# A change to a kernel

A Trainium2 kernel in raw Bass. Each change is traced through the code before it is run; then its result is given, and at the end why.

## The inputs

The reference program's inputs, by name, type and shape:

~~~text
L0_attn_x: float32 [16, 256, 256]
L0_attn_w_q_down: float32 [192, 256]
L0_attn_q_norm_w: float32 [192]
L0_attn_w_q_nope: float32 [2048, 192]
L0_attn_w_q_rope: float32 [1024, 192]
L0_attn_w_kv_down: float32 [64, 256]
L0_attn_kv_norm_w: float32 [64]
L0_attn_w_k_nope: float32 [2048, 64]
L0_attn_w_v_up: float32 [2048, 64]
L0_attn_w_k_rope: float32 [64, 256]
L0_attn_w_o: float32 [256, 2048]
L0_ffn_up_kernel: float32 [256, 1024]
L0_ffn_up_bias: float32 [1024]
L0_ffn_down_kernel: float32 [1024, 256]
L0_ffn_down_bias: float32 [256]
~~~

## The kernel

This version passes the check below. Parts that the changes do not touch are left out, as marked.

~~~python
import math
from contextlib import ExitStack
import concourse.bass as bass
from concourse import mybir
F32, F16, BF16, I32 = mybir.dt.float32, mybir.dt.float16, mybir.dt.bfloat16, mybir.dt.int32
ALU, ACT, AX = mybir.AluOpType, mybir.ActivationFunctionType, mybir.AxisListType
P = 128
B, S, HID = 16, 256, 256
NH, NOPE, ROPE, VD = 16, 128, 64, 128
QC, KVC, FF = 192, 64, 1024
HD = KVC + ROPE
QT = S // P
CT = HID // P
QB = QC - P
QUAD = 4
NQ = NH // QUAD
PAIRS = NH // 2
FT = FF // P
BLOCK = 32
DOWN = QC + KVC + ROPE
SCALE = (NOPE + ROPE) ** -0.5
LN_EPS, RMS_EPS = 1e-5, 1e-6
UP = 64.0
# ... lines 24 to 27 left out
SLOTS = [
    ([("OT", 0), ("ln1", 0)], [("QT", 6)]),
    ([("QT", 7), ("ln1x", 0)], [("OT", 1)]),
    ([("xT", 0)], []),
    ([("OT", 2)], [("D", 0)]),
    ([("D", 1)], [("OT", 3), ("scale", 0)]),
    ([], [("scale", 1), ("projA", 0)]),
    ([("KT", 0)], [("proj", 0)]),
# ... lines 36 to 39 left out
    ([("Q", 4), ("split", 0)], [("QT", 2), ("up", 2), ("gelu", 1)]),
    ([("up", 3), ("Q", 5), ("split", 1)], [("QT", 3), ("gelu", 2)]),
    ([("Q", 6), ("split", 2), ("gelu", 3)], [("QT", 4), ("split", 3)]),
    ([("Q", 7)], [("downA", 0), ("down", 0)]),
    ([("QT", 5)], []),
# ... lines 45 to 68 stand in the diff
FRONT_TASKS = ("ln1", "ln1x", "xT", "D", "scale", "KT", "cT", "Q", "QT")
BACK_TASKS = ("OT", "projA", "proj", "ln2", "x2T", "up", "gelu", "split", "downA", "down")
# ... lines 71 to 78 stand in the diff
    def __init__(self, const, pair=None):
        self.const, self.pair, self.parity = const, pair, const % 2
    def plus(self, d):
        return Batch(self.const + d, self.pair)
    def at(self, per, extra):
        v = per * self.const + extra
        return v if self.pair is None else self.pair * (2 * per) + v
    def first(self):
        return self.pair is None and self.const == 0
    def real(self):
        return self.pair is not None or 0 <= self.const < B
def part(b, slot, i):
    if slot < 0:
        b, slot = b.plus(-1), NH - 1
    jobs = []
    if b.pair is None and b.const < 0:
        return jobs
    for j in SLOTS[slot][i]:
        n = b if j in OWN else b.plus(1) if j[0] in FRONT_TASKS else b.plus(-1)
# ... lines 98 to 103 stand in the diff
def preparations(b, slot, i):
    if slot < 0:
        b, slot = b.plus(-1), NH - 1
    return PREP_SLOTS[slot][i] if b.first() else []
def wait(eng, sem, value):
    if isinstance(value, int) and value <= 0:
        return
    eng.wait_ge(sem, value)
def build(nc, x, w_q_down, q_norm_w, w_q_nope, w_q_rope, w_kv_down, kv_norm_w, w_k_nope, w_v_up,
          w_k_rope, w_o, up_kernel, up_bias, down_kernel, down_bias, rope_table, out):
    ctx = ExitStack()
    with ctx:
        def sb(name, shape, dt=F32):
            return ctx.enter_context(nc.sbuf_tensor(name, shape, dt))
        def sem(name):
            return ctx.enter_context(nc.semaphore(name))
# ... lines 120 to 122 left out
        wdT = sb("wdT", [P, CT, DOWN])
        wa_hi = sb("wa_hi", [P, NH * HD], F16)
        wa_lo = sb("wa_lo", [P, NH * HD], F16)
        wb_hh = sb("wb_hh", [P, NH * HD], F16)
        wb_lo = sb("wb_lo", [QB, NH * HD], F16)
        n_hi = sb("n_hi", [P, PAIRS, HID], F16)
        n_lo = sb("n_lo", [P, PAIRS, HID], F16)
        up_q = sb("up_q", [P, CT, FF], BF16)
        dn_q = sb("dn_q", [P, FT, HID], BF16)
        ub = sb("ub", [P, FT])
# ... lines 133 to 174 left out
        gu = [sb(f"gu{i}", [P, 2, S]) for i in range(2)]
        gv = sb("gv", [P, 2, S])
# ... lines 177 to 182 left out
        def carve(at, n, dt=F32):
# ... lines 184 to 192 left out
        wf_a = carve(0, 2048).rearrange("p (h c) -> p h c", h=NH)
        wf_b = carve(2048, 2048).rearrange("p (h c) -> p h c", h=NH)
# ... lines 195 to 197 left out
        wo_n = sb("wo_n", [P, 2, CT, 4 * VD])
# ... lines 199 to 211 left out
        qn_a, qn_b = small[:, 16:17], small[0:QB, 17:18]
        qs_a, qs_b = small[:, 18:19], small[0:QB, 19:20]
        qr_a, qr_b = small[:, 20:21], small[0:QB, 21:22]
        kvn_c = small[:, 22:23]
        kvn_r = sb("kvn_r", [P, KVC])
# ... lines 217 to 219 left out
        ident_zeroed, ident_made, ident16_made = sem("ident_zeroed"), sem("ident_made"), sem("ident16_made")
        wd_loaded, wq_loaded, wv_loaded = sem("wd_loaded"), sem("wq_loaded"), sem("wv_loaded")
        wo_loaded = [sem(f"wo_loaded{i}") for i in range(2)]
        norms_loaded, vec_loaded, rope_loaded = sem("norms_loaded"), sem("vec_loaded"), sem("rope_loaded")
        up_loaded, dn_loaded = sem("up_loaded"), sem("dn_loaded")
        consts_set = sem("consts_set")
# ... lines 226 to 232 stand in the diff
        xf_loaded = sem("xf_loaded")
        xb_loaded = sem("xb_loaded")
        ln_stats = [sem("ln1_stats"), sem("ln2_stats")]
        ln_aggr = [sem("ln1_aggr"), sem("ln2_aggr")]
        ln_eps_added = [sem("ln1_eps_added"), sem("ln2_eps_added")]
        ln_rstd = [sem("ln1_rstd"), sem("ln2_rstd")]
        xn_ready, x2n_ready = sem("xn_ready"), sem("x2n_ready")
        front_filled, front_act, front_dve = sem("front_filled"), sem("front_act"), sem("front_dve")
        back_filled, back_act, back_dve = sem("back_filled"), sem("back_act"), sem("back_dve")
        rms_eps_added, rms_ready = sem("rms_eps_added"), sem("rms_ready")
        kr_parts, kr_ready = sem("kr_parts"), sem("kr_ready")
        latents_ready, c_hi_ready, c_ready = sem("latents_ready"), sem("c_hi_ready"), sem("c_ready")
        qr_parts, qtok_ready = sem("qr_parts"), sem("qtok_ready")
        logits_ready, max_found, bias_ready = sem("logits_ready"), sem("max_found"), sem("bias_ready")
        probs_ready, probsT_ready = sem("probs_ready"), sem("probsT_ready")
        pt_hi_ready, pt_lo_ready = sem("pt_hi_ready"), sem("pt_lo_ready")
        pv_done, rinv_ready, o_ready = sem("pv_done"), sem("rinv_ready"), sem("o_ready")
        x1_ready, x1b_ready = sem("x1_ready"), sem("x1b_ready")
        gv_ready, gw_ready, gz_ready, gt_ready, g_raw, g_hi_ready, g_ready = (
# ... lines 252 to 263 stand in the diff
            return prep_banks[i % 6] if i < early else b_bank
        def before(i):
            if i < early:
                return i - 6 if i >= 6 else None
            return i - 1 if i > early else early - 1 - (early - 1 - 5) % 6
        def prep_count(i):
            return sum(j[2] == prep[i][2] for j in prep[:i + 1])
        def prep_free(pe, i):
            if before(i) is not None:
                pe.wait_ge(prep_act if prep[before(i)][2] == "act" else prep_dve, prep_count(before(i)))
        def front_bank(n, j):
            return f_bank[(NF * n.parity + FRONT.index(j)) % 2]
        def free_front(pe, n, j):
            k = FRONT.index(j) - 2
# ... lines 278 to 280 left out
            old = FRONT[k]
            if old[0] in ACT_LAST:
                pe.wait_ge(front_act, m.at(NF, FRONT.index(old) + 1))
            else:
                pe.wait_ge(front_dve, m.at(NFD, FRONT_DVE.index(old) + 1))
        def free_back(pe, n, j):
            k = BACK.index(j) - 1
            m = n if k >= 0 else n.plus(-1)
            if m.pair is None and m.const < 0:
                pe.wait_ge(prep_act, prep_count(len(prep) - 1))
                return
            old = BACK[k]
            if old[0] in ACT_LAST:
                pe.wait_ge(back_act, m.at(NBA, BACK_ACT.index(old) + 1))
            else:
                pe.wait_ge(back_dve, m.at(NBD, BACK_DVE.index(old) + 1))
        def flat(a):
            return a.rearrange("p a b -> p (a b)")
        def blocks_of(a):
            return a.rearrange("p (n e) -> p n e", e=BLOCK)
# ... lines 301 to 306 stand in the diff
        outr = out.rearrange("b (t p) c -> b p t c", p=P)
        @block.sync
        def _(sp):
            def load_front(n):
                wait(sp, xn_ready, n.at(QT, 0))
# ... lines 312 to 316 left out
            def load_back(n):
                wait(sp, x1_ready, n.at(1, 0))
# ... lines 319 to 324 left out
            sp.dma_start(wd_n[0:QB, 1, :], w_q_down[P:QC, :]).then_inc(wd_loaded, 16)
            sp.dma_start(wd_n[QB:P, 1, :], w_kv_down).then_inc(wd_loaded, 16)
            load_front(Batch(0))
# ... lines 328 to 336 left out
            sp.wait_ge(prep_filled, prep_at["rb", 1] + 1)
            sp.dma_start(w_nat.rearrange("p (m f) -> p m f", m=CT),
                         up_kernel.rearrange("(m p) f -> p m f", p=P)).then_inc(up_loaded, 16)
            load_front(Batch(1))
            sp.wait_ge(prep_filled, prep_at["upT", 3] + 1)
            sp.dma_start(w_nat.rearrange("p (m d) -> p m d", m=FT),
                         down_kernel.rearrange("(m p) d -> p m d", p=P)).then_inc(dn_loaded, 16)
            for k in (2, 3):
                sp.wait_ge(prep_filled, prep_at["wo", 2 * k - 3] + 1)
# ... lines 346 to 351 left out
            iteration(Batch(1))
            with sp.Fori(0, B // 2 - 2) as pair:
                iteration(Batch(2, pair))
                iteration(Batch(3, pair))
            for b in range(B - 2, B + 1):
                iteration(Batch(b))
            sp.wait_ge(stored, 16 * B)
        @block.gpsimd
        def _(pool):
# ... lines 361 to 365 left out
                pool.memset(ap, v).then_inc(consts_set, 1)
            def maximum(k):
                pool.wait_ge(max_asked, k + 1)
                pool.partition_all_reduce(mx[:, 2 * k + 8:2 * k + 10], mx[:, 2 * k:2 * k + 2], P,
# ... lines 370 to 376 stand in the diff
                elif kind == "blocks":
                    pool.wait_ge(blocks_ready, k + 1)
                    pool.tensor_tensor(blocks_of(w_x), blocks_of(w_T), spread(blk[:, 2, :]),
                                       ALU.mult).then_inc(x_scaled, 1)
                    pool.wait_ge(sign_ready, k + 1)
                    pool.tensor_tensor(blocks_of(w_16[:]), blocks_of(w_16[:]), spread(blk[:, 3, :]),
                                       ALU.mult).then_inc(step_ready, 1)
# ... lines 384 to 390 left out
            def task(n, j):
                kind, k = j
                if kind == "ln1" or kind == "ln2":
                    if kind == "ln2":
# ... lines 395 to 397 left out
                        pool.tensor_tensor(x1b[:], x1[:], db[:].unsqueeze(1).to_broadcast([P, QT, HID]),
                                           ALU.add).then_inc(x1b_ready, 1)
                    ln(n, int(kind == "ln2"))
                elif kind == "D":
                    pool.wait_ge(front_act, n.at(NF, FRONT.index(j) + 1))
# ... lines 403 to 405 left out
                    r = raw[:, k, QC + KVC:DOWN]
                    pool.tensor_tensor(kr[:, 0, :], r, rope[:, k, 0, :], ALU.mult).then_inc(kr_parts, 1)
                    h = ROPE // 2
                    pool.tensor_tensor(kr[:, 1, 0:h], r[:, h:ROPE], rope[:, k, 1, 0:h],
                                       ALU.mult).then_inc(kr_parts, 1)
                    pool.tensor_tensor(kr[:, 1, h:ROPE], r[:, 0:h], rope[:, k, 1, h:ROPE],
                                       ALU.mult).then_inc(kr_parts, 1)
                    pool.wait_ge(kr_parts, n.at(3 * QT, 3 * k + 3))
                    pool.tensor_tensor(kt[:, k, KVC:HD], kr[:, 0, :], kr[:, 1, :],
                                       ALU.add).then_inc(kr_ready, 1)
                elif kind == "Q":
                    pool.wait_ge(front_act, n.at(NF, FRONT.index(j) + 1))
                    q, t, hf = qtok[k % 4][:, :, KVC:HD], k % 2, ROPE // 2
                    cos, sin = rope[:, t, 0, :], rope[:, t, 1, :]
                    pool.tensor_tensor(qr[k % 2][:, 0], q, cos.unsqueeze(1).to_broadcast([P, QUAD, ROPE]),
                                       ALU.mult).then_inc(qr_parts, 1)
                    pool.tensor_tensor(qr[k % 2][:, 1, :, 0:hf], q[:, :, hf:ROPE],
                                       sin[:, 0:hf].unsqueeze(1).to_broadcast([P, QUAD, hf]),
                                       ALU.mult).then_inc(qr_parts, 1)
                    pool.tensor_tensor(qr[k % 2][:, 1, :, hf:ROPE], q[:, :, 0:hf],
                                       sin[:, hf:ROPE].unsqueeze(1).to_broadcast([P, QUAD, hf]),
                                       ALU.mult).then_inc(qr_parts, 1)
# ... lines 428 to 437 stand in the diff
                    pool.wait_ge(gw_ready, n.at(4, k + 1))
                    pool.tensor_tensor(gz[:], gw[:], u, ALU.mult).then_inc(gz_ready, 1)
# ... lines 440 to 450 stand in the diff
                        for j in preparations(b, slot, i):
                            prep_task(j)
                        for n, j in part(b, slot, i):
                            task(n, j)
            pool.wait_ge(vec_loaded, 16 * 2)
            iteration(Batch(0))
            iteration(Batch(1))
            with pool.Fori(0, B // 2 - 2) as pair:
                iteration(Batch(2, pair))
                iteration(Batch(3, pair))
            for b in range(B - 2, B + 1):
                iteration(Batch(b))
        @block.scalar
        def _(act):
            act.dma_start(qn_a, q_norm_w[0:P].unsqueeze(1)).then_inc(norms_loaded, 16)
            act.dma_start(qn_b, q_norm_w[P:QC].unsqueeze(1)).then_inc(norms_loaded, 16)
            act.dma_start(kvn_r[:], kv_norm_w.unsqueeze(0).to_broadcast([P, KVC])).then_inc(norms_loaded, 16)
            act.dma_start(kvn_c[0:KVC], kv_norm_w.unsqueeze(1)).then_inc(norms_loaded, 16)
            act.dma_start(kvn_c[KVC:P], kv_norm_w.unsqueeze(1)).then_inc(norms_loaded, 16)
            act.dma_start(rope[:], rope_table.rearrange("(t p) w c -> p t w c", p=P)).then_inc(rope_loaded, 16)
            act.dma_start(ub_n[:], up_bias.rearrange("(f p) -> f p", p=P)).then_inc(vec_loaded, 16)
            act.dma_start(db[:], down_bias.unsqueeze(0).to_broadcast([P, HID])).then_inc(vec_loaded, 16)
            act.wait_ge(ident_made, 1)
# ... lines 474 to 483 stand in the diff
                    ins = act.activation(woT[:, k % 2].rearrange("p h c -> p (h c)"), src[:], ACT.Copy)
                elif kind == "n":
                    if k == 0:
                        act.wait_ge(norms_loaded, 16 * 5)
                    ins = act.activation(nf[:, 2 * k:2 * k + 2, :].rearrange("p j c -> p (j c)"), src[:],
                                         ACT.Copy, scale=kvn_c)
                elif kind in ("upT", "dnT"):
                    ins = act.activation(w_T[:, 512 * k:512 * (k + 1)], src[:], ACT.Copy)
                elif kind == "upB":
                    ins = act.activation(up_q[:, k, :], src[:].bitcast(BF16), ACT.Copy)
                else:
                    ins = act.activation(dn_q[:, 4 * k:4 * k + 4, :].rearrange("p f d -> p (f d)"),
                                         src[:].bitcast(BF16), ACT.Copy)
                ins.then_inc(prep_act, 1)
            def prep_task(j):
# ... lines 499 to 504 stand in the diff
                        act.wait_ge(prep_filled, prep_at["upB", CT - 1] + 1)
                    act.activation(w_16[:], w_T, ACT.Sign).then_inc(sign_ready, 1)
                    act.wait_ge(x_scaled, k + 1)
                    act.activation(w_x, w_x, ACT.Abs).then_inc(x_abs, 1)
            def task(n, j):
                kind, k = j
                if kind in ("xT", "D", "KT", "cT", "Q", "QT"):
                    src = front_bank(n, j)
                    act.wait_ge(front_filled, n.at(NF, FRONT.index(j) + 1))
                    if kind == "xT":
                        act.activation(xT[:], src[:].rearrange("p (m s) -> p m s", m=CT),
                                       ACT.Copy).then_inc(front_act, 1)
                    elif kind == "D":
                        act.activation(sq[:, k, 0:QC], src[:, 0:QC], ACT.Square, scale=QC ** -0.5,
                                       accum_out=ssq[:, k, 0:1])
                        act.activation(sq[:, k, QC:QC + KVC], src[:, QC:QC + KVC], ACT.Square, scale=KVC ** -0.5,
                                       accum_out=ssq[:, k, 1:2])
                        act.activation(raw[:, k, :], src[:, 0:DOWN], ACT.Copy).then_inc(front_act, 1)
                    elif kind == "KT":
                        act.activation(k_hi[n.parity][:], src[:, 0:S], ACT.Copy,
                                       scale=UP).then_inc(front_act, 1)
                    elif kind == "cT":
                        act.activation(ca_hi[:], src[:, 0:S], ACT.Copy, scale=UP)
                        act.activation(cb[0:QB, :], src[0:QB, S:2 * S], ACT.Copy,
                                       scale=UP).then_inc(front_act, 1)
                    elif kind == "Q":
                        act.activation(qtok[k % 4][:].rearrange("p h c -> p (h c)"), src[:],
                                       ACT.Copy).then_inc(front_act, 1)
                    else:
                        g, t = k // 2, k % 2
                        act.activation(q_hi[n.parity][:, QUAD * g:QUAD * g + QUAD, tok(t)],
                                       src[:].rearrange("p (h s) -> p h s", h=QUAD),
                                       ACT.Copy, scale=1.0 / UP).then_inc(front_act, 1)
                elif kind in ("OT", "x2T", "up"):
                    act.wait_ge(back_filled, n.at(NB_, BACK.index(j) + 1))
                    if kind == "OT":
                        t, half = k % 2, k // 2
                        act.activation(ot_hi[:, 4 * half:4 * half + 4, tok(t)],
                                       b_bank[:].rearrange("p (j s) -> p j s", j=4),
                                       ACT.Copy, scale=1.0 / PLIFT).then_inc(back_act, 1)
                    elif kind == "x2T":
                        act.activation(x2_hi[:], b_bank[:].rearrange("p (m s) -> p m s", m=CT), ACT.Copy,
                                       scale=UP).then_inc(back_act, 1)
                    else:
                        if k >= 2:
                            act.wait_ge(g_ready, n.at(4, k - 1))
                        for i in range(2):
                            last = act.activation(gu[k % 2][:, i, :], b_bank[:, S * i:S * (i + 1)],
# ... lines 553 to 558 stand in the diff
                    act.activation(gt[:], gz[:], ACT.Tanh, scale=GELU_C * GELU_A).then_inc(gt_ready, 1)
            def exps(n, h):
                act.wait_ge(bias_ready, n.at(NH, h + 1))
                wait(act, probsT_ready, n.at(NH, h - 1))
                for t in range(QT):
                    last = act.activation(pr[h % 2][:, t, :], l_bank[h % 2][:, S * t:S * (t + 1)], ACT.Exp,
                                          scale=inv_s, bias=ebias[:, h % 2, t:t + 1],
                                          accum_out=rsum[:, h, t:t + 1])
                last.then_inc(probs_ready, 1)
            def pt_high(n, h):
                act.wait_ge(probsT_ready, n.at(NH, h + 1))
                wait(act, pv_done, n.at(NH, h - 1))
                act.activation(pt_hi[h % 2][:].rearrange("p k s -> p (k s)"), t_bank[h % 2][:],
                               ACT.Copy, scale=PLIFT).then_inc(pt_hi_ready, 1)
            def split_high(g):
                cols = slice(512 * g, 512 * (g + 1))
                if g == 0:
                    act.wait_ge(w_scaled, 1)
                act.activation(wa_hi[:, cols], flat(wf_a)[:, cols], ACT.Copy, scale=s_w)
# ... lines 578 to 592 stand in the diff
                for n, j in part(b, slot, i):
                    task(n, j)
            def iteration(b):
                for slot in range(NH):
                    if head(b, slot - 1):
# ... lines 598 to 602 left out
            iteration(Batch(0))
            iteration(Batch(1))
            with act.Fori(0, B // 2 - 2) as pair:
                iteration(Batch(2, pair))
                iteration(Batch(3, pair))
            for b in range(B - 2, B + 1):
                iteration(Batch(b))
        @block.vector
        def _(dve):
            steps = [0]
            def step(ins):
                steps[0] += 1
                ins.then_inc(prep_step, 1)
                dve.wait_ge(prep_step, steps[0])
            def low(dst, src, high, factor):
                return dve.scalar_tensor_tensor(out=dst, in0=src, scalar=factor, in1=high, op0=ALU.mult,
                                                op1=ALU.subtract)
            def over_partitions(k):
                step(dve.tensor_scalar(mx[:, 2 * k:2 * k + 2], mx[:, 2 * k:2 * k + 2], 1e-30, None, ALU.max))
                dve.sem_inc(max_asked, 1)
# ... lines 623 to 626 left out
            def scale_of(m, s, inv, top):
                power(m)
                step(dve.reciprocal(s, m))
                step(dve.tensor_scalar(s, s, top, None, ALU.mult))
                step(dve.tensor_scalar(inv, m, 1.0 / top, None, ALU.mult))
            step(dve.memset(mx[:], 0.0))
            dve.wait_ge(wd_loaded, 16 * 4)
            step(dve.tensor_reduce(mx[0:ROPE, 0:1], wd_n[0:ROPE, 2, :], AX.X, ALU.max,
                                   apply_absolute_value=True))
            m, _m = over_partitions(0)
            scale_of(m, small[:, 32:33], inv_kr, 1.0)
# ... lines 638 to 667 stand in the diff
                m, m2 = over_partitions(1)
                step(dve.tensor_tensor(m, m, m2, ALU.max))
                scale_of(m, s_w, inv_s, WMAX)
                step(dve.tensor_scalar(inv_s, inv_s, 1.0 / UP, None, ALU.mult))
                dve.sem_inc(w_scaled, 1)
            def split_low(g):
                cols = slice(512 * g, 512 * (g + 1))
                dve.wait_ge(w_high, g + 1)
                low(wb_lo[:, cols], flat(wf_b)[0:QB, cols], wb_hh[0:QB, cols], s_w[0:QB])
# ... lines 677 to 683 stand in the diff
                        dve.wait_ge(step_ready, k)
                    step(dve.tensor_reduce(amax, blocks_of(w_T), AX.X, ALU.max, apply_absolute_value=True))
                    if k == 0:
                        step(dve.tensor_reduce(mx[:, 4:5], amax, AX.X, ALU.max))
                    step(dve.tensor_scalar(sc, amax, 1e-30, None, ALU.max))
                    power(sc)
                    step(dve.tensor_scalar(sc, sc, 0.25, None, ALU.mult))
                    step(dve.reciprocal(inv, sc))
                    step(dve.tensor_scalar(half, sc, 0.5, None, ALU.mult))
                    dve.sem_inc(blocks_ready, 1)
                elif kind == "levels":
                    if k % 3 == 0:
                        dve.wait_ge(x_abs, k // 3 + 1)
                        step(dve.tensor_scalar(w_c, w_x, 5.0, 2.0, ALU.is_ge, ALU.mult))
                        mids = (3.5, 2.5)
                    elif k % 3 == 1:
                        step(dve.tensor_scalar(w_c, w_c, 2.0, None, ALU.mult))
# ... lines 701 to 706 left out
                elif kind == "values":
                    dve.wait_ge(step_ready, k + 1)
                    dve.tensor_tensor(w_16[:], w_16[:], w_c, ALU.mult).then_inc(quantised, 1)
                elif kind == "bound":
                    dve.wait_ge(prep_act, prep_count(prep_at["ub", 0]))
                    step(dve.tensor_reduce(mx[:, 5:6], ub[:], AX.X, ALU.max, apply_absolute_value=True))
                    m, m2 = over_partitions(2)
                    step(dve.tensor_scalar(m, m, 2 * 1.5 * HID, None, ALU.mult))
# ... lines 715 to 718 left out
                elif kind == "nscale":
                    dve.wait_ge(prep_act, prep_count(prep_at["n", 3]))
# ... lines 721 to 727 left out
            def ln(n, which, src):
                for t in range(QT):
                    dve.bn_stats(st[:, which, t, :], src[:, t, :]).then_inc(ln_stats[which], 1)
# ... lines 731 to 734 left out
            def ln_apply(n, which, src, dst, ready):
                dve.wait_ge(ln_rstd[which], n.at(1, 1))
                for t in range(QT):
                    dve.tensor_scalar(dst[:, t, :], src[:, t, :], mv[:, which, t, 0:1],
                                      rstd[:, which, t:t + 1], ALU.subtract, ALU.mult).then_inc(ready, 1)
            def task(n, j):
# ... lines 741 to 746 left out
                elif kind in ("KT", "cT", "QT"):
                    dve.wait_ge(front_act, n.at(NF, FRONT.index(j) + 1))
                    src = front_bank(n, j)
                    if kind == "KT":
                        low(k_lo[n.parity][:], src[:, 0:S], k_hi[n.parity][:], UP).then_inc(front_dve, 1)
                    elif kind == "cT":
                        low(cb[QB:P, :], src[0:QB, S:2 * S], cb[0:QB, :], UP)
                        low(ca_lo[:], src[:, 0:S], ca_hi[:], UP).then_inc(front_dve, 1)
# ... lines 755 to 760 left out
                elif kind == "scale":
# ... lines 762 to 764 left out
                    dve.tensor_scalar(kt[:, k, 0:KVC], raw[:, k, QC:QC + KVC], rms[:, k, 1:2], None,
                                      ALU.mult).then_inc(latents_ready, 1)
                    dve.wait_ge(latents_ready, n.at(QT, k + 1))
                    dve.tensor_scalar(c_hi[n.parity][:, k, :], kt[:, k, 0:KVC], UP, None,
                                      ALU.mult).then_inc(c_hi_ready, 1)
# ... lines 770 to 772 left out
                elif kind == "OT":
                    t, half = k % 2, k // 2
                    dve.wait_ge(back_act, n.at(NBA, BACK_ACT.index(j) + 1))
                    hs = slice(4 * half, 4 * half + 4)
                    low(ot_lo[:, hs, tok(t)], b_bank[:].rearrange("p (j s) -> p j s", j=4),
                        ot_hi[:, hs, tok(t)], 1.0 / PLIFT).then_inc(back_dve, 1)
                elif kind == "proj":
                    dve.wait_ge(back_filled, n.at(NB_, BACK.index(j) + 1))
# ... lines 781 to 785 left out
                    dve.sem_inc(back_dve, 1)
# ... lines 787 to 789 left out
                elif kind == "x2T":
                    dve.wait_ge(back_act, n.at(NBA, BACK_ACT.index(j) + 1))
                    low(x2_lo[:], b_bank[:].rearrange("p (m s) -> p m s", m=CT), x2_hi[:],
                        UP).then_inc(back_dve, 1)
                elif kind == "split":
                    dve.wait_ge(gt_ready, n.at(4, k + 1))
                    dve.scalar_tensor_tensor(out=gt[:], in0=gt[:], scalar=1.0, in1=gu[k % 2][:],
                                             op0=ALU.add, op1=ALU.mult).then_inc(g_raw, 1)
                    dve.wait_ge(g_raw, n.at(4, k + 1))
                    dve.tensor_scalar(g_hi[:, 2 * k:2 * k + 2, :], gt[:], s_g, None,
                                      ALU.mult).then_inc(g_hi_ready, 1)
# ... lines 801 to 803 left out
                elif kind == "down":
                    dve.wait_ge(back_filled, n.at(NB_, BACK.index(j) + 1))
                    dve.wait_ge(x1b_ready, n.at(1, 1))
                    wait(dve, stored, n.at(16, 0))
                    dve.scalar_tensor_tensor(out=ob[:], in0=b_bank[:].rearrange("p (t c) -> p t c", t=QT),
                                             scalar=inv_g, in1=x1b[:], op0=ALU.mult,
                                             op1=ALU.add).then_inc(ob_ready, 1)
                    dve.wait_ge(ob_ready, n.at(1, 1))
                    dve.sem_inc(back_dve, 1)
            def maxes(n, h):
# ... lines 814 to 817 left out
                dve.tensor_scalar(ebias[:, h % 2, :], nmax[:, h % 2, :], inv_s, None, ALU.mult).then_inc(bias_ready, 1)
# ... lines 819 to 822 left out
            def normalise(n, g):
                hs = slice(QUAD * g, QUAD * g + QUAD)
                dve.wait_ge(pv_done, n.at(NH, QUAD * g + QUAD))
                if g == 0 and not n.first():
                    dve.wait_ge(back_filled, n.at(NB_, 4 - NB_))
                dve.reciprocal(rinv[:, hs, :], rsum[:, hs, :]).then_inc(rinv_ready, 1)
                dve.wait_ge(rinv_ready, n.at(NQ, g + 1))
                dve.tensor_tensor(otok[:, :, hs, :].rearrange("p t h c -> p h t c"),
# ... lines 831 to 845 stand in the diff
                for n, j in part(b, slot, i):
                    task(n, j)
            def iteration(b):
                for slot in range(NH):
# ... lines 850 to 858 left out
            iteration(Batch(0))
            iteration(Batch(1))
            with dve.Fori(0, B // 2 - 2) as pair:
                iteration(Batch(2, pair))
                iteration(Batch(3, pair))
            for b in range(B - 2, B + 1):
                iteration(Batch(b))
        @block.tensor
        def _(pe):
            def pairs(out_, terms):
                for i, (a, b) in enumerate(terms):
# ... lines 870 to 873 left out
            def prepare(kind, k):
                i = prep_at[kind, k]
                prep_free(pe, i)
                dst = prep_bank(i)
                if kind == "wd":
                    if k == 0:
                        pe.wait_ge(wd_loaded, 16 * 4)
                        pe.wait_ge(kr_scaled, 1)
# ... lines 882 to 884 left out
                elif kind in ("ma", "mb"):
                    pe.wait_ge(wq_loaded, 16 * 3)
                    rows, cols = (P, slice(0, P)) if kind == "ma" else (QB, slice(P, QC))
# ... lines 888 to 890 left out
                elif kind in ("ra", "rb"):
                    rows, cols = (P, slice(0, P)) if kind == "ra" else (QB, slice(P, QC))
# ... lines 893 to 904 left out
                elif kind == "n":
                    pe.wait_ge(prep_act, prep_count(prep_at["wo", 2 * k + 1]))
# ... lines 907 to 938 left out
                last.then_inc(prep_filled, 1)
            def job(n, j):
                kind, k = j
                if j in FRONT:
                    free_front(pe, n, j)
                    dst = front_bank(n, j)
# ... lines 945 to 962 left out
                    elif kind == "Q":
                        g, t = k // 2, k % 2
                        if k == 0:
                            pe.wait_ge(front_dve, n.at(NFD, FRONT_DVE.index(("cT", 0)) + 1))
                        if n.first() and t == 0:
                            pe.wait_ge(w_split, g + 1)
# ... lines 969 to 979 left out
                else:
# ... lines 981 to 984 left out
                    if kind == "OT":
                        t, half = k % 2, k // 2
                        if t == 0:
                            pe.wait_ge(o_ready, n.at(NQ, 2 * half + 2))
# ... lines 989 to 1017 left out
                    if kind not in ("projA", "downA"):
                        last.then_inc(back_filled, 1)
            def logits(n, h):
                if h % QUAD == 0:
                    pe.wait_ge(front_dve, n.at(NFD, FRONT_DVE.index(("QT", 2 * (h // QUAD) + 1)) + 1))
                wait(pe, probs_ready, n.at(NH, h - 1))
# ... lines 1024 to 1029 left out
            def transpose_probs(n, h):
                pe.wait_ge(probs_ready, n.at(NH, h + 1))
                wait(pe, pt_lo_ready, n.at(NH, h - 1))
# ... lines 1033 to 1037 left out
            def values(n, h):
# ... lines 1039 to 1041 left out
                if h % QUAD == 0:
                    wait(pe, o_ready, n.at(NQ, h // QUAD))
                p = n.parity
                for t in range(QT):
                    at = KVC * (2 * (h % QUAD) + t)
                    last = pairs(o_bank[:, at:at + KVC],
# ... lines 1048 to 1070 stand in the diff
                        values(*head(b, slot - 3))
                    if head(b, slot):
                        logits(*head(b, slot))
                    jobs(b, slot, 0)
# ... lines 1075 to 1077 left out
            iteration(Batch(0))
            iteration(Batch(1))
            with pe.Fori(0, B // 2 - 2) as pair:
                iteration(Batch(2, pair))
                iteration(Batch(3, pair))
            for b in range(B - 2, B + 1):
                iteration(Batch(b))
# ... lines 1085 to 1111 left out
~~~

## The check

Each version is built for the chip and then run in the instruction-level simulator with its race detector on. The run must end, and the outputs must be finite and agree with the reference within bounds. A version can fail by a data race, a semaphore race, a deadlock, NaN or inf, wrong values, a read of memory that it has not written, or a refusal by the build. The simulator fills memory that was never written with NaN and refuses most reads of bytes that still belong to an earlier tile.

## Change 1, to the kernel above

~~~diff
--- before.py
+++ after.py
@@ -45,24 +45,33 @@
 ]
 OWN = (("QT", 6), ("QT", 7))
 PREP_SLOTS = [
-    ([("upT", 0)], [("upT", 1)]),
-    ([("upT", 2)], [("upT", 3)]),
-    ([("blocks", 0), ("wo", 0)], [("abs", 0), ("wo", 1)]),
-    ([("n", 0)], [("wo", 2)]),
-    ([("wo", 3), ("levels", 0)], [("n", 1)]),
-    ([("wo", 4), ("levels", 1)], [("wo", 5)]),
-    ([("n", 2), ("levels", 2)], [("wo", 6)]),
-    ([("wo", 7), ("values", 0)], [("n", 3)]),
-    ([("upB", 0)], [("upB", 1), ("bound", 0)]),
-    ([("dnT", 0)], [("dnT", 1)]),
-    ([("dnT", 2)], [("dnT", 3)]),
-    ([("blocks", 1)], [("abs", 1), ("nscale", 0)]),
-    ([("levels", 3)], []),
-    ([("levels", 4)], []),
-    ([("levels", 5)], [("values", 1)]),
+    ([("values", 0)], [("upB", 0)]),
+    ([("upB", 1)], [("dnT", 0)]),
+    ([("dnT", 1)], [("dnT", 2)]),
+    ([("dnT", 3)], [("blocks", 1)]),
+    ([("wo", 0), ("abs", 1)], [("wo", 1)]),
+    ([("n", 0), ("levels", 3)], [("wo", 2)]),
+    ([("wo", 3)], [("n", 1), ("levels", 4)]),
+    ([("wo", 4)], [("wo", 5)]),
+    ([("n", 2), ("levels", 5)], [("wo", 6)]),
+    ([("wo", 7)], [("n", 3), ("values", 1)]),
     ([("dnB", 0)], [("dnB", 1)]),
+    ([("nscale", 0)], []),
+    ([("bound", 0)], []),
+    ([], []),
+    ([], []),
+    ([], []),
 ]
-PREP_ROLES = ("upT", "wo", "n", "upB", "dnT", "dnB")
+PROLOGUE = [
+    ("wd", 0), ("wd", 1), "front", "front", "front", "front", "front",
+    ("ma", 0), ("ma", 1), ("mb", 0), ("mb", 1), ("ra", 0), ("ra", 1), ("rb", 0), ("rb", 1),
+    "front", "front", ("ub", 0), "front", "front", ("wscale", 0),
+    ("upT", 0), ("upT", 1), ("upT", 2), ("upT", 3), ("wsplit", 0), ("wsplit", 1), ("blocks", 0),
+    ("abs", 0), "front", "front", ("wsplit", 2), "front", ("levels", 0), "front", ("wsplit", 3), "front",
+    "front", ("levels", 1), "front", "front", "front", ("levels", 2), "front", "front", "front", "front",
+    "front",
+]
+PREP_ROLES = ("wd", "ma", "mb", "ra", "rb", "ub", "upT", "wo", "n", "upB", "dnT", "dnB")
 FRONT = [j for s in SLOTS for part in s for j in part
          if j[0] in ("xT", "D", "KT", "cT", "Q", "QT") and j not in OWN] + list(OWN)
 BACK = [j for s in SLOTS for part in s for j in part if j[0] in ("OT", "proj", "x2T", "up", "down")]
@@ -71,8 +80,6 @@
 ACT_LAST = ("xT", "D", "Q", "up")
 FRONT_DVE = [j for j in FRONT if j[0] not in ACT_LAST]
 BACK_ACT = [j for j in BACK if j[0] not in ("proj", "down")]
-_front = [j for s in SLOTS for part in s for j in part if j[0] in FRONT_TASKS and j not in OWN]
-FIRST, THEN = _front[:_front.index(("KT", 0))], _front[_front.index(("KT", 0)):]
 BACK_DVE = [j for j in BACK if j[0] not in ACT_LAST]
 NF, NFD, NB_, NBA, NBD = len(FRONT), len(FRONT_DVE), len(BACK), len(BACK_ACT), len(BACK_DVE)
 class Batch:
@@ -98,6 +105,10 @@
         if n.real():
             jobs.append((n, j))
     return jobs
+def prologue():
+    front = iter([j for slot in SLOTS for part in slot for j in part
+                  if j[0] in FRONT_TASKS and j not in OWN])
+    return [(Batch(0), next(front)) if j == "front" else (None, j) for j in PROLOGUE]
 def head(b, h):
     n, h = (b, h) if h >= 0 else (b.plus(-1), h + NH)
     return (n, h) if n.real() else None
@@ -226,7 +237,8 @@
         prep_filled, prep_act, prep_dve = sem("prep_filled"), sem("prep_act"), sem("prep_dve")
         prep_step = sem("prep_step")
         max_asked, max_given = sem("max_asked"), sem("max_given")
-        kr_scaled, w_scaled, w_high, w_split = (sem(n) for n in ("kr_scaled", "w_scaled", "w_high", "w_split"))
+        kr_scaled, norms_scaled, w_scaled, w_high, w_split = (
+            sem(n) for n in ("kr_scaled", "norms_scaled", "w_scaled", "w_high", "w_split"))
         blocks_ready, x_scaled, x_abs, sign_ready, step_ready, quantised, n_split, g_scaled = (
             sem(n) for n in ("blocks_ready", "x_scaled", "x_abs", "sign_ready", "step_ready", "quantised",
                              "n_split", "g_scaled"))
@@ -252,12 +264,10 @@
             sem(n) for n in ("gv_ready", "gw_ready", "gz_ready", "gt_ready", "g_raw", "g_hi_ready", "g_ready"))
         ob_ready, stored = sem("ob_ready"), sem("stored")
         block = ctx.enter_context(nc.Block())
-        prep = ([("wd", k, "act") for k in range(CT)] + [("ma", k, "dve") for k in range(2)]
-                + [("mb", k, "dve") for k in range(2)] + [("ra", k, "dve") for k in range(2)]
-                + [("rb", k, "dve") for k in range(2)] + [("ub", 0, "act")])
+        prep = [j for j in PROLOGUE if j[0] in PREP_ROLES]
         early = len(prep)
-        prep += [(kind, k, "act") for slot in PREP_SLOTS for part in slot for kind, k in part
-                 if kind in PREP_ROLES]
+        prep += [j for slot in PREP_SLOTS for part in slot for j in part if j[0] in PREP_ROLES]
+        prep = [(kind, k, "dve" if kind in ("ma", "mb") else "act") for kind, k in prep]
         prep_at = {(j[0], j[1]): i for i, j in enumerate(prep)}
         prep_banks = [bank[i] for i in (0, 1, 2, 3, 4, 7)]
         def prep_bank(i):
@@ -301,6 +311,12 @@
         def spread(v):
             return v.unsqueeze(2).to_broadcast([P, 2048 // BLOCK, BLOCK])
         s_w = small[:, 33:34]
+        def run_prologue(task, prep_task):
+            for n, j in prologue():
+                if n:
+                    task(n, j)
+                else:
+                    prep_task(j)
         def tok(t):
             return slice(t * P, (t + 1) * P)
         xr = x.rearrange("b (t p) c -> b p t c", p=P)
@@ -370,7 +386,9 @@
                                           bass.bass_isa.ReduceOp.max).then_inc(max_given, 1)
             def prep_task(j):
                 kind, k = j
-                if kind == "bound":
+                if kind == "wscale":
+                    maximum(1)
+                elif kind == "bound":
                     maximum(2)
                 elif kind == "nscale":
                     maximum(3)
@@ -428,10 +446,8 @@
                     pool.wait_ge(qr_parts, n.at(24, 3 * k + 3))
                     pool.tensor_tensor(q, qr[k % 2][:, 0], qr[k % 2][:, 1], ALU.add).then_inc(qtok_ready, 1)
                 elif kind == "up":
-                    pool.wait_ge(back_act, n.at(NBA, BACK_ACT.index(j) + 1))
                     wait(pool, gt_ready, n.at(4, k))
                     u = gu[k % 2][:]
-                    pool.tensor_tensor(gv[:], u, u, ALU.mult).then_inc(gv_ready, 1)
                     pool.wait_ge(gv_ready, n.at(4, k + 1))
                     pool.tensor_tensor(gw[:], gv[:], gelu_k[:].unsqueeze(1).to_broadcast([P, 2, S]),
                                        ALU.add).then_inc(gw_ready, 1)
@@ -440,11 +456,7 @@
             maximum(0)
             pool.wait_ge(consts_set, 4)
             pool.wait_ge(rope_loaded, 16)
-            for j in FIRST:
-                task(Batch(0), j)
-            maximum(1)
-            for j in THEN:
-                task(Batch(0), j)
+            run_prologue(task, prep_task)
             def iteration(b):
                 for slot in range(NH):
                     for i in range(2):
@@ -474,10 +486,17 @@
             act.activation(ident16[:], ident[:], ACT.Copy).then_inc(ident16_made, 1)
             def read_out(kind, k):
                 i = prep_at[kind, k]
+                if prep[i][2] != "act":
+                    return
                 act.wait_ge(prep_filled, i + 1)
                 src = prep_bank(i)
                 if kind == "wd":
                     ins = act.activation(wdT[:, k, :], src[:, 0:DOWN], ACT.Copy)
+                elif kind in ("ra", "rb"):
+                    rows, s, dst = (P, qr_a, wf_a) if kind == "ra" else (QB, qr_b, wf_b)
+                    act.wait_ge(norms_scaled, 1)
+                    ins = act.activation(dst[0:rows, 8 * k:8 * k + 8, KVC:HD],
+                                         src[0:rows].rearrange("p (h c) -> p h c", h=8), ACT.Copy, scale=s)
                 elif kind == "ub":
                     ins = act.activation(ub[:], src[:, 0:FT], ACT.Copy)
                 elif kind == "wo":
@@ -499,6 +518,8 @@
                 kind, k = j
                 if kind in PREP_ROLES:
                     read_out(kind, k)
+                elif kind == "wsplit":
+                    split_high(k)
                 elif kind == "abs":
                     act.wait_ge(prep_act, prep_count(prep_at["upT" if k == 0 else "dnT", 3]))
                     if k:
@@ -553,6 +574,9 @@
                                                   ACT.Identity, scale=1.0 / UP,
                                                   bias=ub[:, 2 * k + i:2 * k + i + 1])
                         last.then_inc(back_act, 1)
+                        act.wait_ge(back_act, n.at(NBA, BACK_ACT.index(j) + 1))
+                        wait(act, gw_ready, n.at(4, k))
+                        act.activation(gv[:], gu[k % 2][:], ACT.Square).then_inc(gv_ready, 1)
                 elif kind == "gelu":
                     act.wait_ge(gz_ready, n.at(4, k + 1))
                     wait(act, g_ready, n.at(4, k))
@@ -578,15 +602,7 @@
                 act.activation(wb_hh[0:QB, cols], flat(wf_b)[0:QB, cols], ACT.Copy, scale=s_w[0:QB])
                 act.activation(wb_hh[QB:P, cols], flat(wf_b)[0:QB, cols], ACT.Copy,
                                scale=s_w[0:QB]).then_inc(w_high, 1)
-            for k in range(CT):
-                read_out("wd", k)
-            for j in FIRST:
-                task(Batch(0), j)
-            for g in range(NQ):
-                split_high(g)
-            read_out("ub", 0)
-            for j in THEN:
-                task(Batch(0), j)
+            run_prologue(task, prep_task)
             def tasks(b, slot, i):
                 for j in preparations(b, slot, i):
                     prep_task(j)
@@ -638,30 +654,25 @@
             step(dve.tensor_scalar(wd_n[0:ROPE, 2, :], wd_n[0:ROPE, 2, :], small[0:ROPE, 32:33], None,
                                    ALU.mult))
             dve.sem_inc(kr_scaled, 1)
-            def products():
+            def scale_norms():
                 dve.wait_ge(norms_loaded, 16 * 5)
                 for q, s, r in ((qn_a, qs_a, qr_a), (qn_b, qs_b, qr_b)):
                     step(dve.tensor_scalar(s, q, SCALE, None, ALU.mult))
                     step(dve.tensor_scalar(r, s, inv_kr[0:q.shape[0]], None, ALU.mult))
-                for i, (kind, k, who) in enumerate(prep):
-                    if who != "dve":
-                        continue
-                    dve.wait_ge(prep_filled, i + 1)
-                    src = prep_bank(i)
-                    hs = slice(8 * k, 8 * k + 8)
-                    if kind in ("ma", "mb"):
-                        rows, s, dst = (P, qs_a, wf_a) if kind == "ma" else (QB, qs_b, wf_b)
-                        ins = dve.scalar_tensor_tensor(
-                            out=dst[0:rows, hs, 0:KVC], in0=src[0:rows].rearrange("p (h c) -> p h c", h=8),
-                            scalar=s, in1=kvn_r[0:rows].unsqueeze(1).to_broadcast([rows, 8, KVC]),
-                            op0=ALU.mult, op1=ALU.mult)
-                    else:
-                        rows, s, dst = (P, qr_a, wf_a) if kind == "ra" else (QB, qr_b, wf_b)
-                        ins = dve.tensor_scalar(dst[0:rows, hs, KVC:HD],
-                                                src[0:rows].rearrange("p (h c) -> p h c", h=8), s, None,
-                                                ALU.mult)
-                    ins.then_inc(prep_dve, 1)
-                dve.wait_ge(prep_dve, 8)
+                dve.sem_inc(norms_scaled, 1)
+            def product(kind, k):
+                i = prep_at[kind, k]
+                dve.wait_ge(prep_filled, i + 1)
+                src = prep_bank(i)
+                hs = slice(8 * k, 8 * k + 8)
+                rows, s, dst = (P, qs_a, wf_a) if kind == "ma" else (QB, qs_b, wf_b)
+                dve.scalar_tensor_tensor(
+                    out=dst[0:rows, hs, 0:KVC], in0=src[0:rows].rearrange("p (h c) -> p h c", h=8),
+                    scalar=s, in1=kvn_r[0:rows].unsqueeze(1).to_broadcast([rows, 8, KVC]),
+                    op0=ALU.mult, op1=ALU.mult).then_inc(prep_dve, 1)
+            def scale_weights():
+                dve.wait_ge(prep_dve, prep_count(prep_at["mb", 1]))
+                dve.wait_ge(prep_act, prep_count(prep_at["rb", 1]))
                 step(dve.tensor_reduce(mx[:, 2:3], flat(wf_a), AX.X, ALU.max, apply_absolute_value=True))
                 step(dve.tensor_reduce(mx[0:QB, 3:4], flat(wf_b)[0:QB], AX.X, ALU.max,
                                        apply_absolute_value=True))
@@ -677,7 +688,15 @@
                 low(wa_lo[:, cols], flat(wf_a)[:, cols], wa_hi[:, cols], s_w).then_inc(w_split, 1)
             def prep_task(j):
                 kind, k = j
-                if kind == "blocks":
+                if kind in ("ma", "mb"):
+                    if j == ("ma", 0):
+                        scale_norms()
+                    product(kind, k)
+                elif kind == "wscale":
+                    scale_weights()
+                elif kind == "wsplit":
+                    split_low(k)
+                elif kind == "blocks":
                     amax, sc, inv, half = (blk[:, i, :] for i in range(4))
                     dve.wait_ge(prep_act, prep_count(prep_at["upT" if k == 0 else "dnT", 3]))
                     if k:
@@ -831,15 +850,7 @@
                                   o_bank[:].rearrange("p (h t c) -> p h t c", h=QUAD, t=QT),
                                   rinv[:, hs, :].unsqueeze(3).to_broadcast([P, QUAD, QT, KVC]),
                                   ALU.mult).then_inc(o_ready, 1)
-            for j in (("ln1", 0), ("ln1x", 0)):
-                task(Batch(0), j)
-            products()
-            for j in FIRST[2:]:
-                task(Batch(0), j)
-            for g in range(NQ):
-                split_low(g)
-            for j in THEN:
-                task(Batch(0), j)
+            run_prologue(task, prep_task)
             def tasks(b, slot, i):
                 for j in preparations(b, slot, i):
                     prep_task(j)
@@ -1048,23 +1059,18 @@
                                  [(w[h % 2][:, k, tok(t)], c[p][:, k, :]) for k in range(QT)
                                   for w, c in ((pt_hi, c_hi), (pt_hi, c_lo), (pt_lo, c_hi))])
                 last.then_inc(pv_done, 1)
-            for k in range(CT):
-                prepare("wd", k)
-            for j in FRONT[:3]:
-                job(Batch(0), j)
-            for kind in ("ma", "mb", "ra", "rb"):
-                for k in range(2):
-                    prepare(kind, k)
-            prepare("ub", 0)
-            for j in FRONT[3:-len(OWN)]:
-                job(Batch(0), j)
+            def prep_task(j):
+                if j[0] in PREP_ROLES:
+                    prepare(*j)
+            def task(n, j):
+                if j in FRONT + BACK or j[0] in ("projA", "downA"):
+                    job(n, j)
+            run_prologue(task, prep_task)
             def jobs(b, slot, i):
-                for kind, k in preparations(b, slot, i):
-                    if kind in PREP_ROLES:
-                        prepare(kind, k)
+                for j in preparations(b, slot, i):
+                    prep_task(j)
                 for n, j in part(b, slot, i):
-                    if j in FRONT + BACK or j[0] in ("projA", "downA"):
-                        job(n, j)
+                    task(n, j)
             def iteration(b):
                 for slot in range(NH):
                     if head(b, slot - 3):
~~~

### Trace

**Step 1. Hunks in order.**
- `PREP_SLOTS` is rewritten. `upT`, `blocks 0`, `abs 0` and `levels 0..2` leave it. `nscale` sits in slot 11 and `bound` in slot 12. `PROLOGUE` is added and `PREP_ROLES` grows.
- `FIRST`/`THEN` go; `prologue()` is new.
- Semaphore `norms_scaled` is added.
- `prep` is built from `PROLOGUE` and `PREP_SLOTS`. `ma`/`mb` belong to "dve", everything else to "act". This moves `early`, PSUM prep banks, `prep_act` and `prep_dve`.
- `run_prologue` is added and every engine calls it.
- GPSIMD: `wscale` calls `maximum(1)`. `up` loses the `gv` product and its `back_act` wait.
- ScalarE: `ra`/`rb` read-outs into `wf_a`/`wf_b`, `wsplit`, and a Square into `gv`.
- VectorE: `products()` becomes `scale_norms`, `product`, `scale_weights`, with `wsplit` as a task.
- TensorE: `prep_task` and `task` wrappers.

**Step 2. Does the number of "front" entries match the front tasks?** Front tasks outside `OWN`: ln1, ln1x, xT, D×2, scale×2, KT, cT, Q×8, QT×6 = 23. `PROLOGUE` holds 5 + 4 + 5 + 8 + 1 = 23, by its printed rows. The first nine are ln1, ln1x, xT, D0, D1, scale0, scale1, then KT and (from omitted slots, by its place before Q) cT. `next(front)` neither runs dry nor leaves a task behind.

**Step 3. PSUM prep banks.** Prologue indices: wd 0–1, ma 2–3, mb 4–5, ra 6–7, rb 8–9, ub 10, upT 11–14, so `early` = 15. For i = 6, `before` is 0 (wd0, act): wait `prep_act` ≥ 1. For i = 8, `before` is 2 (ma0, dve): `prep_dve` ≥ 1. For i = 14, `before` is 8 (rb0, act): wd0, wd1, ra0, ra1, rb0 gives 5. For i = 15 (upB0), `before` gives 14 − (9 % 6) = 11, and 11 % 6 = 5, the sixth prep bank; `prep_count(11)` = 8. The reuse arithmetic holds, taking the sixth bank to be `b_bank`, whose definition is left out.
The first logits reuse other prep banks. ScalarE reads upT, and `abs 0` makes it wait for `prep_act` ≥ 11 before the Q copies. TensorE reaches logits through `front_dve`, which follows those copies. That chain orders the banks.

**Step 4. The new ScalarE scale of ra/rb.** `act.wait_ge(norms_scaled, 1)` precedes the read of `qr_a`/`qr_b`. VectorE writes both inside `step`, which waits for completion, and then runs `dve.sem_inc(norms_scaled, 1)`. The reduction over `wf_a` waits for both `prep_dve` = 4 and `prep_act` = 6 in `scale_weights`, so all writers are covered. A PSUM source and an SBUF output are legal for ScalarE.

**Step 5. Does wsplit feed Q in time?** TensorE Q at k = 0 waits for `w_split` ≥ 1, and `wsplit 0` and `wsplit 1` precede it in every stream. Q4 needs 3, and `wsplit 2` stands after the eleventh front task, while Q4 cannot come before the fourteenth. Q6 needs 4, and `wsplit 3` stands before the fourteenth. No cycle there.
`w_T`, `w_x` and `w_c` are now written before the last splits read `wf_a` and `wf_b`. Their carving is in left-out lines, so overlap cannot be decided here.

**Step 6. The Square.** ScalarE writes `gu[k % 2]`, increments `back_act`, waits for that same increment, waits for `gw_ready` ≥ `n.at(4, k)`, then squares into `gv`. The wait protects the previous `gv` from the GPSIMD reader. Could it block? At up 2, `gw_ready` ≥ 2 needs gw 1, which needs `gt_ready` ≥ 1, i.e. gelu 0, issued earlier. At up 3, gw 2 needs gelu 1, which stands in the previous part. GPSIMD's reading of `u` is ordered by `gv_ready`, whose increment follows the completed `gu`. No fault.

**Step 7. Level tasks.** VectorE `levels 0` waits for `x_abs` ≥ 1 after `abs 0`; `values 0` in slot 0 waits for `step_ready` ≥ 1, given by GPSIMD after the sign. dnT0 in slot 1 overwrites `w_T`, whose VectorE and GPSIMD readers finished before `x_scaled`, which ScalarE waited for in `abs 0`. These hold.

**Step 8. The swapped reductions.** GPSIMD serves a request by index:
`pool.wait_ge(max_asked, k + 1)`, then the reduce over `mx[:, 2 * k:2 * k + 2]` with `.then_inc(max_given, 1)`.
VectorE asks with `dve.sem_inc(max_asked, 1)`, a plain +1 whatever k is. The scheme therefore requires requests in the order 0, 1, 2, 3. `bound` is index 2 (`maximum(2)`, `over_partitions(2)`) and `nscale` is index 3 (`maximum(3)`).
The old order was `("bound", 0)` in slot 8, then `("nscale", 0)` in slot 11. The new list reads `([("nscale", 0)], [])` in slot 11 and `([("bound", 0)], [])` in slot 12. Is index 3 now served before index 2 was asked?

Values by hand:
- Start: request 0 gives `max_asked` = 1, and `maximum(0)` makes `max_given` = 1.
- Prologue `wscale`: request 1 gives `max_asked` = 2, `max_given` = 2.
- Slots 0–10: values, upB, dnT, blocks, abs, wo, n, levels and dnB; `maximum` is printed only for `wscale`, `bound` and `nscale`.
- Slot 11: VectorE runs `nscale` and its request raises `max_asked` to 3. GPSIMD enters `maximum(3)` and waits for `max_asked` ≥ 4.

The fourth increment can come only from VectorE's `bound` in slot 12.

**Step 9. Can VectorE get to `bound`?** Lines 623–626 (the rest of `over_partitions`) and 721–727 (the body of `nscale`) are left out. What is printed: `over_partitions` returns `m, m2`, consumed at once by `scale_of(m, ...)`, `step(dve.tensor_tensor(m, m, m2, ALU.max))` or `step(dve.tensor_scalar(m, m, ...))`. Those are the maxima GPSIMD writes, and `max_given` exists to announce them. A consumer on another engine has to wait for the new increment: the Trainium skill's overview states that engines run in parallel and meet only through semaphores. Whichever value beyond the already reached 2 is awaited, 3 or 4, GPSIMD cannot give it, being stuck at `max_asked` ≥ 4. VectorE needs `max_given` to move, and GPSIMD needs `max_asked` to move: a closed circle.

**Step 10. Does another increment break the circle?** `max_asked` is incremented only in `over_partitions`; both preparations run once, since `preparations` requires `b.first()`. GPSIMD executes in its program order and cannot pass the wait to serve `maximum(2)`. Running out of slots does not help either, because both streams hold in slot 11 of batch 0.

**Step 11. Weighing.** The swap of `nscale` and `bound` stops VectorE and GPSIMD on every schedule in the first batch, before any output. The only rival is a possible overlap of `w_T`, `w_x` or `w_c` with `wf_a`/`wf_b` in the prologue, which would be met earlier but rests on unseen lines. Bank reuse, norms, splits and the Square close. The forecast is a deadlock: GPSIMD waiting for `max_asked` ≥ 4 with the count at 3, VectorE waiting for `max_given`.

Verdict before the run: it deadlocks (chance of passing: 4 in 100).

### Result

The version deadlocked.

~~~text
DeadlockException: Deadlock detected!
simulate(): machine quiescent with 29 timeline(s) still parked — deadlock:
  core 0 I-1152: parked on SemWait { wait: SyncWait { sync_type: semaphore, id: 162, ant_name: Some("bias_ready"), wait_mode: sem_ge_imm, wait_value: Some(13), wait_reg: None }, receive_overhead_ns: 4 }
  core 0 I-2776: parked on SemWait { wait: SyncWait { sync_type: semaphore, id: 119, ant_name: Some("max_given"), wait_mode: sem_ge_imm, wait_value: Some(4), wait_reg: None }, receive_overhead_ns: 7 }
  core 0 I-287: parked on SemWait { wait: SyncWait { sync_type: semaphore, id: 118, ant_name: Some("max_asked"), wait_mode: sem_ge_imm, wait_value: Some(4), wait_reg: None }, receive_overhead_ns: 35 }
[cut]
~~~

## Trying a fix

Steps 8 to 10 found it: `max_asked` at 4 is GPSIMD's `maximum(3)`, `max_given` at 4 is likely VectorE's matching wait, and `bias_ready` at 13 is ScalarE's `exps` for head 12 held up behind them. The message is cut after these. `bound` must precede `nscale`.

~~~diff
--- before.py
+++ after.py
@@ -57,6 +57,6 @@
     ([("wo", 7)], [("n", 3), ("values", 1)]),
     ([("dnB", 0)], [("dnB", 1)]),
+    ([("bound", 0)], []),
     ([("nscale", 0)], []),
-    ([("bound", 0)], []),
     ([], []),
     ([], []),
~~~

With `bound` in slot 11 the third request meets `maximum(2)`, and `nscale` in slot 12 brings the count to 4 for `maximum(3)`. Both inputs, `ub` and `n` 3, are read out by then, and batch 0's back tasks start only in the next iteration. No count moves. The remaining risk is a race or wrong values that the deadlock hid, for instance over carved buffers in left-out lines; the swap probably suffices. Chance of passing: 88 in 100.

The patched version passed the check.

The run confirms that asking for `bound` before `nscale` removes the deadlock, and no race or wrong value showed behind it; the patched version was not run on a chip. The patch cures the fault: it gives up only the exchanged order of these two tasks. "likely VectorE's matching wait" leans on left-out lines of `over_partitions`.

## Why change 1 failed

The rule that decides the case: requests for a cross-partition maximum are matched by count, not by name, because `over_partitions` adds a plain one to `max_asked` while `maximum(k)` begins with `pool.wait_ge(max_asked, k + 1)`. The first kernel has the same counting lines, and only its slot order, index 2 before index 3, protected them.

A chip would hang too (not run): the waits are plain semaphore waits that no increment can meet, and the Trainium skill's page on debugging hangs names unsatisfiable semaphore waits as a cause.

The trace in hindsight. The forecast of the trace was right, and Step 8 decided it.

Step 1 is false in "every engine calls it": the diff adds calls on GPSIMD, ScalarE, VectorE and TensorE, four of the five streams, with none on sync. The verdict does not depend on it.

Step 9 rested on left-out lines and offered "3 or 4"; the message gives 4.

Step 5's doubt about `w_T`, `w_x` and `w_c` overlapping `wf_a`/`wf_b` rests on unseen lines. The patched version keeps that order, so its pass answers the doubt for the simulator. Step 3 assumed the sixth prep bank is `b_bank`; that line is not printed.

To carry over. When a change reorders tasks that share one counting semaphore, list the increments in the new order and compare them with the index-based threshold each task waits for.
